# A change to a kernel

A Trainium2 kernel in raw Bass. Each change is traced through the code before it is run; then its result is given, and at the end why.

## The inputs

From the reference program:

~~~python
kernel_name = 'mk_macaron_d1_jaxref_r8_966d9e'
~~~

The reference program's inputs, by name, type and shape:

~~~text
L0_attn_hidden_states: float32 [16, 256, 128]
L0_attn_Wq: float32 [128, 128]
L0_attn_Wk: float32 [128, 128]
L0_attn_Wv: float32 [128, 128]
L0_attn_Wb: float32 [128, 4]
L0_attn_conv_q_w: float32 [128, 4]
L0_attn_conv_k_w: float32 [128, 4]
L0_attn_conv_v_w: float32 [128, 4]
L0_attn_ms_w3: float32 [128, 3]
L0_attn_ms_w15: float32 [128, 15]
L0_attn_ms_w31: float32 [128, 31]
L0_attn_kernel_mix_w: float32 [96, 32]
L0_attn_channel_mixer_w: float32 [128, 128]
L0_attn_fusion_w1: float32 [140, 256]
L0_attn_fusion_b1: float32 [256]
L0_attn_fusion_w2: float32 [256, 12]
L0_attn_fusion_b2: float32 [12]
L0_attn_o_norm_w: float32 [32]
L0_attn_Wo: float32 [128, 128]
L0_ffn_gate_w: float32 [8, 128]
L0_ffn_wi_gate: float32 [8, 512, 128]
L0_ffn_wi_up: float32 [8, 512, 128]
L0_ffn_wo: float32 [8, 128, 512]
~~~

## The kernel

This version passes the check below. Parts that the changes do not touch are left out, as marked.

~~~python
from contextlib import ExitStack
import numpy as np
import concourse.bass as bass
from concourse import mybir
F32 = mybir.dt.float32
F32R = mybir.dt.float32r
BF16 = mybir.dt.bfloat16
U32 = mybir.dt.uint32
ALU = mybir.AluOpType
ACT = mybir.ActivationFunctionType
AX = mybir.AxisListType
P = 128
BATCH, SEQ, D = 16, 256, 128
H, DH = 4, 32
CHUNK = 32
NT = BATCH * SEQ // P
# ... lines 17 to 21 left out
E, TOPK, F = 8, 2, 512
# ... lines 23 to 34 left out
GRP = 8
# ... lines 36 to 43 left out
NGRP = NT // GRP
# ... lines 45 to 89 left out
class Memory:
    def __init__(self, nc, ctx):
        self.nc, self.ctx = nc, ctx
    def sb(self, name, shape, dt=F32):
        return self.ctx.enter_context(self.nc.sbuf_tensor(name, list(shape), dt))
    def ps(self, name, shape, dt=F32):
        return self.ctx.enter_context(self.nc.psum_tensor(name, list(shape), dt))
    def sem(self, name):
        return self.ctx.enter_context(self.nc.semaphore(name))
# ... lines 99 to 208 left out
            last = pool.tensor_tensor(k.lag_lo[:, at, :], self.full[:, at, :], k.lag_hi[:, at, :], ALU.subtract)
            if n + 3 < PASSES:
                yield
        last.then_inc(folded, 1)
        pool.wait_ge(folded, 8)
        yield
class Steps:
    def __init__(self, eng, sem, base=0):
        self.eng, self.sem, self.base, self.n = eng, sem, base, 0
    def done(self, ins):
        self.n += 1
        ins.then_inc(self.sem, 1)
        self.eng.wait_ge(self.sem, self.base + self.n)
def scatter(pool, k, io, j, sent):
    pool.indirect_dma_start(io.queue, bass.IndirectOffsetOnAxis(ap=k.slot[:, j, 1:2], axis=0),
                            k.xn[:, j, :], None, bounds_check=SLOTS - 1, oob_is_err=False).then_inc(sent, 16)
def line_up(pool, k, io, j):
    pool.indirect_dma_start(io.line, bass.IndirectOffsetOnAxis(ap=k.slot[:, j, 0:1], axis=0),
                            k.wide[:, j, :], None, bounds_check=SLOTS - 1, oob_is_err=False).then_inc(k.lined, 16)
def gather(pool, table, index, dst, got):
    pool.indirect_dma_start(dst, None, table, bass.IndirectOffsetOnAxis(ap=index, axis=0)).then_inc(got, 16)
def table_rows(table, g):
    return table[1 + g * GRP * P:1 + (g + 1) * GRP * P, :].rearrange("(n p) d -> p n d", p=P)
def pick_rows(pool, table, k, q, dst, begin, end, got):
    for s in range(begin, end):
        gather(pool, table, k.inv[:, q * CT + s:q * CT + s + 1], dst[:, s, :], got[s] if q % E == 0 else got)
def find_spots(dve, link, place, base, lane):
    link(dve.tensor_scalar(base, place, -(P - 1) / 2.0, ROUND, ALU.add, ALU.add))
    link(dve.tensor_scalar(base, base, -ROUND, None, ALU.add))
    link(dve.tensor_tensor(lane, place, base, ALU.subtract))
def mark_spots(dve, link, k, g, base, lane, by_lane, by_base, spots, marked):
    dve.tensor_tensor(by_lane, bc(k.spots[:, S_LANE:S_LANE + P].unsqueeze(1), [P, GRP, P]),
                      bc(lane.unsqueeze(2), [P, GRP, P]), ALU.is_equal)
    link(dve.tensor_tensor(by_base, bc(k.spots[:, S_BASE:S_BASE + NL].unsqueeze(1), [P, GRP, NL]),
                           bc(base.unsqueeze(2), [P, GRP, NL]), ALU.is_equal))
    dve.tensor_scalar(spots[:, :, 0, :], by_base, k.spots[:, S_ROW:S_ROW + 1], None, ALU.mult)
    dve.tensor_tensor(spots[:, :, 1, :], by_base,
                      bc(k.spots[:, S_TILE + g * GRP:S_TILE + (g + 1) * GRP].unsqueeze(2), [P, GRP, NL]),
                      ALU.mult).then_inc(marked, 1)
def add_up(pool, io, token, src, stored):
    pool.indirect_dma_start(io.out, bass.IndirectOffsetOnAxis(ap=token, axis=0), src, None,
                            bounds_check=NTOK + SPARE - 1, oob_is_err=True, compute_op=ALU.add).then_inc(stored, 16)
def replace(pool, io, token, src, stored):
    pool.indirect_dma_start(io.out, bass.IndirectOffsetOnAxis(ap=token, axis=0), src, None,
                            bounds_check=NTOK + SPARE - 1, oob_is_err=True).then_inc(stored, 16)
def deliver(pool, io, token, src, stored):
    pool.indirect_dma_start(io.token, bass.IndirectOffsetOnAxis(ap=token, axis=0), src, None,
                            bounds_check=NTOK - 1, oob_is_err=False).then_inc(stored, 16)
def route(nc, io, keep, raw):
    k = keep
    with ExitStack() as ctx:
        m = Memory(nc, ctx)
        sem = lambda s: m.sem("r1_" + s)
        sb = lambda s, shape, dt=F32: m.sb("r1_" + s, shape, dt)
        stat, mv = sb("stat", [P, GRP, 6]), sb("mv", [P, GRP, 2])
        std, rstd, offset = sb("std", [P, NT]), sb("rstd", [P, NT]), sb("offset", [P, NT])
        level, spread = sb("level", [P, NT]), sb("spread", [P, NT])
        xT = sb("xT", [P, GRP * P])
        logit = sb("logit", [P, GRP, E])
        top, index = sb("top", [P, NT, 8]), [sb(f"index{i}", [P, GRP, 8], U32) for i in range(2)]
        hot = sb("hot", [P, GRP, TOPK, E], BF16)
        seen = [sb(f"seen{i}", [P, 1, TOPK * E], BF16) for i in range(2)]
        more = sb("more", [P, TOPK * E])
        prod, pos = sb("prod", [P, GRP * TOPK, E]), sb("pos", [P, GRP, TOPK])
        place, valid = sb("place", [P, NT, TOPK]), sb("valid", [P, NT, TOPK])
        warm = sb("warm", [P, 2 * P], BF16)
        gap, ratio, share = sb("gap", [P, NT]), sb("ratio", [P, NT]), sb("share", [P, NT, TOPK])
        base, lane, found = sb("base", [P, GRP]), sb("lane", [P, GRP]), sb("found", [P, NL])
        by_lane, by_base = sb("by_lane", [P, GRP, P], BF16), sb("by_base", [P, GRP, NL], BF16)
        spots = sb("spots", [P, GRP, 2, NL], BF16)
        tri = sb("tri", [P, 2 * P])
        ptr = m.ps("r1_ptr", [P, 2, 512])
        pidle = m.ps("r1_pidle", [P, 512])
        plog = [m.ps(f"r1_plog{i}", [P, 512]) for i in range(2)]
        ppos, plist, pbase = (m.ps("r1_" + n, [P, 512]) for n in ("ppos", "plist", "pbase"))
        chain = sem("chain")
        xgot, cleared, cgot, wiped = [sem(f"xgot{i}") for i in range(NGRP)], sem("cleared"), sem("cgot"), sem("wiped")
        sgot, later = sem("sgot"), sem("later")
        summed, centred = sem("summed"), sem("centred")
        varied, rooted, factored, normed = sem("varied"), sem("rooted"), sem("factored"), sem("normed")
# ... lines 289 to 295 stand in the diff
        block = ctx.enter_context(nc.Block(no_gpsimd_drain=True))
        @block.sync
        def _(sp):
            x = io.x.rearrange("(n p) d -> p n d", p=P)
            def keep_rows(g):
                sp.wait_ge(normed, g + 1)
                sp.dma_start(table_rows(io.table, g), k.xn[:, own(g), :]).then_inc(k.tabled, 16)
            sp.dma_start(k.x[:, own(0), :], x[:, own(0), :]).then_inc(xgot[0], 16)
            sp.dma_start(k.const[:], io.const).then_inc(cgot, 16)
            sp.dma_start(k.gate[:], io.gate).then_inc(cgot, 16)
            sp.dma_start(tri[:], io.tri).then_inc(cgot, 16)
            for g in range(1, NGRP):
                sp.dma_start(k.x[:, own(g), :], x[:, own(g), :]).then_inc(xgot[g], 16)
            sp.wait_ge(wiped, 4)
            clear(sp, io.queue, CLEARS, raw.blank, cleared)
            sp.dma_start(k.spots[:], io.spots).then_inc(sgot, 16)
            load_expert(sp, io, k.w, 0, later)
            for dst, src in raw.mix_loads(io):
                sp.dma_start(dst, src).then_inc(mgot, 16)
            loads = raw.loads(io, k)
            for dst, src in loads:
                sp.dma_start(dst, src).then_inc(later, 16)
            sp.dma_start(io.rows[SLOTS:SLOTS + 1, :], raw.blank[0:1, 0:D]).then_inc(later, 16)
            sp.dma_start(io.table[0:1, :], raw.blank[0:1, 0:ROW]).then_inc(k.tabled, 16)
            keep_rows(0)
            keep_rows(1)
            keep_rows(2)
            keep_rows(3)
            sp.wait_ge(later, 16 * (len(loads) + 2))
        @block.vector
        def _(dve):
            steps = Steps(dve, chain)
            link = steps.done
            def first_statistics():
                dve.wait_ge(xgot[0], 16)
                for j in range(GRP):
                    last = dve.bn_stats(stat[:, j, :], k.x[:, j, :])
                link(last)
                for j in range(GRP):
                    last = dve.bn_aggr(mv[:, j, :], stat[:, j, :])
                last.then_inc(varied, 1)
            def centre():
                dve.wait_ge(summed, 1)
                dve.scalar_tensor_tensor(k.gate[:], plist[:, 0:E], -1.0 / D, k.gate[:], ALU.mult, ALU.add).then_inc(centred, 1)
            def factor(g):
                dve.wait_ge(rooted, g + 1)
                link(dve.reciprocal(rstd[:, own(g)], std[:, own(g)]))
                if g:
                    dve.tensor_tensor(offset[:, own(g)], level[:, own(g)], rstd[:, own(g)], ALU.mult).then_inc(factored, 1)
                else:
                    dve.scalar_tensor_tensor(offset[:, own(g)], mv[:, :, 0], -1.0, rstd[:, own(g)],
                                             ALU.mult, ALU.mult).then_inc(factored, 1)
            def rank(g):
                dve.wait_ge(scored, g + 1)
                link(dve.tensor_copy(logit[:].rearrange("p a b -> p (a b)"), plog[g % 2][:, 0:GRP * E]))
                for j in range(GRP):
                    last = dve.max(top[:, g * GRP + j, :], logit[:, j, :])
                link(last)
                for j in range(GRP):
                    last = dve.max_index(index[g % 2][:, j, :], top[:, g * GRP + j, :], logit[:, j, :])
                last.then_inc(ranked, 1)
            def one_hot(g):
                dve.wait_ge(ranked, g + 1)
                link(dve.tensor_tensor(
                    hot[:], bc(k.const[:, C_IOTA:C_IOTA + E].unsqueeze(1).unsqueeze(1), [P, GRP, TOPK, E]),
                    bc(index[g % 2][:, :, 0:TOPK].unsqueeze(3), [P, GRP, TOPK, E]), ALU.is_equal))
                dve.sem_inc(counted, 1)
            def tally(g):
                link(dve.tensor_reduce(more[:], hot[:].rearrange("p a b c -> p (b c) a"), AX.X, ALU.add))
                link(dve.tensor_tensor(k.count[:], k.count[:], more[:], ALU.add))
                dve.tensor_copy(seen[(g + 1) % 2][:, 0, :], k.count[:])
            def assign(g):
                dve.wait_ge(placed, g + 1)
                link(dve.tensor_tensor(prod[:], ppos[:, 0:GRP * TOPK * E].rearrange("p (a b) -> p a b", b=E),
                                       hot[:].rearrange("p a b c -> p (a b) c"), ALU.mult))
                link(dve.tensor_reduce(pos[:].rearrange("p a b -> p (a b)"), prod[:], AX.X, ALU.add))
                dve.tensor_scalar(valid[:, own(g), :], pos[:], float(CAP), None, ALU.is_lt)
                link(dve.scalar_tensor_tensor(place[:, own(g), :], index[g % 2][:, :, 0:TOPK], float(CAP), pos[:],
                                              ALU.mult, ALU.add))
                link(dve.scalar_tensor_tensor(place[:, own(g), :], place[:, own(g), :], -float(SLOTS), valid[:, own(g), :],
                                              ALU.add, ALU.mult))
                dve.tensor_scalar(k.slot[:, own(g), :], place[:, own(g), :], float(SLOTS), None, ALU.add).then_inc(slotted, 1)
            def mark(g):
                if not g:
                    dve.wait_ge(sgot, 16)
                find_spots(dve, link, place[:, own(g), 0], base[:], lane[:])
                behind(dve, listed, g)
                mark_spots(dve, link, k, g, base[:], lane[:], by_lane[:], by_base[:], spots[:], marked)
            dve.memset(warm[:], 0.0).then_inc(warmed, 1)
            for i, eps in enumerate((LN_EPS, L2_EPS, RMS_EPS)):
                last = dve.memset(k.eps[:, i:i + 1], eps)
            last.then_inc(warmed, 1)
            dve.memset(seen[0][:], 0.0)
            dve.memset(k.slot[:], 0)
            dve.memset(k.xn[:, :, D + 1:ROW], 0.0)
            link(dve.memset(k.count[:], 0.0))
            first_statistics()
            centre()
            dve.wait_ge(cgot, 48)
            dve.tensor_copy(k.upper[:], tri[:, 0:P])
            dve.tensor_copy(k.ones[:], tri[:, P:2 * P])
            dve.tensor_copy(k.xn[:, :, D], k.const[:, C_TOKEN:C_TOKEN + NT])
            factor(0)
            rank(0)
            one_hot(0)
            tally(0)
            rank(1)
            assign(0)
            one_hot(1)
            tally(1)
            factor(1)
            mark(0)
            assign(1)
            rank(2)
            one_hot(2)
            tally(2)
            factor(2)
            mark(1)
            assign(2)
            rank(3)
            factor(3)
            one_hot(3)
            mark(2)
            link(dve.tensor_tensor(gap[:], top[:, :, 1], top[:, :, 0], ALU.subtract))
            dve.tensor_tensor(gap[:], gap[:], rstd[:], ALU.mult).then_inc(gapped, 1)
            assign(3)
            mark(3)
            dve.wait_ge(listed, NGRP)
            link(dve.tensor_copy(found[:], plist[:, 0:NL]))
            dve.tensor_tensor(k.inv[:], found[:], plist[:, NL:2 * NL], ALU.add).then_inc(indexed, 1)
            dve.wait_ge(based, 1)
            dve.tensor_copy(raw.base[:].rearrange("p a b -> p (a b)"), pbase[:, 0:3 * D])
            dve.wait_ge(powered, 1)
            link(dve.tensor_scalar(gap[:], ratio[:], 1.0, None, ALU.add))
            link(dve.reciprocal(share[:, :, 0], gap[:]))
            link(dve.tensor_tensor(share[:, :, 1], share[:, :, 0], ratio[:], ALU.mult))
            dve.scalar_tensor_tensor(k.share[:], share[:], 0.5, valid[:], ALU.mult, ALU.mult)
        @block.scalar
        def _(act):
            def root(g):
                if g:
                    act.wait_ge(squared, g)
                    act.activation(std[:, own(g)], spread[:, own(g)], ACT.Sqrt, bias=k.eps[:, 0:1],
                                   scale=1.0 / D).then_inc(rooted, 1)
                else:
# ... lines 441 to 448 stand in the diff
                    last = act.activation(k.xn[:, j, 0:D], k.x[:, j, :], ACT.Square, bias=level[:, j:j + 1],
                                          accum_out=spread[:, j:j + 1])
                last.then_inc(squared, 1)
            def normalise(g):
                act.wait_ge(factored, g + 1)
                for j in range(g * GRP, (g + 1) * GRP):
                    last = act.activation(k.xn[:, j, 0:D], k.x[:, j, :], ACT.Identity, bias=offset[:, j:j + 1],
                                          scale=rstd[:, j:j + 1])
                last.then_inc(normed, 1)
            def keep(g):
                for n in range(2):
                    act.wait_ge(turned, g * 2 + n + 1)
                    act.activation(xT[:, n * 512:n * 512 + 512], ptr[:, n, :], ACT.Copy).then_inc(evac, 1)
            act.wait_ge(warmed, 2)
            act.activation(ratio[:, 0:3], k.eps[:], ACT.Sqrt)
# ... lines 464 to 480 stand in the diff
        @block.tensor
        def _(pe):
            def turn(g):
                pe.wait_ge(xgot[g], 16)
                for n in range(2):
                    behind(pe, evac, 2 * g + n - 1 if g else 0)
                    for j in range(4):
                        mm = pe.transpose(ptr[:, n, j * P:j * P + P], k.x[:, g * GRP + n * 4 + j, :],
                                          k.const[:, C_ID:C_ID + P])
                    mm.then_inc(turned, 1)
            def score(g):
                if not g:
# ... lines 493 to 507 stand in the diff
                pe.matmul(ppos[:, 0:GRP * TOPK * E], k.upper[:], flat, start=True, stop=False)
                for j in range(GRP - 1):
                    pe.matmul(ppos[:, (j + 1) * TOPK * E:GRP * TOPK * E], k.ones[:],
                              bc(flat[:, j:j + 1, :], [P, GRP - 1 - j, TOPK * E]), start=False, stop=False)
                pe.matmul(ppos[:, 0:GRP * TOPK * E], k.ones[:], bc(seen[g % 2][:], [P, GRP, TOPK * E]),
                          start=False, stop=True).then_inc(placed, 1)
            def list_spots(g):
                pe.wait_ge(marked, g + 1)
                for j in range(GRP):
                    at = g * GRP + j
                    mm = pe.matmul(plist[:, 0:2 * NL], by_lane[:, j, :], spots[:, j, :, :].rearrange("p t a -> p (t a)"),
                                   start=(at == 0), stop=(at == NT - 1))
                mm.then_inc(listed, 1)
            pe.wait_ge(warmed, 1)
            for _ in range(24):
                pe.matmul(pidle[:, 0:2 * P], warm[:, 0:P], warm[:], start=True, stop=True)
            pe.wait_ge(cgot, 48)
            pe.matmul(plist[:, 0:E], tri[:, P:2 * P], k.gate[:], start=True, stop=True).then_inc(summed, 1)
            keep_clock(pe, k, pidle, 4)
            for g in range(2):
# ... lines 528 to 543 stand in the diff
            count(2)
            keep_clock(pe, k, pidle, 12)
            list_spots(2)
            count(3)
# ... lines 548 to 554 stand in the diff
        def _(pool):
            pool.memset(raw.blank[:], 0.0).then_inc(wiped, 1)
            pool.memset(raw.mixT[:], 0.0).then_inc(wiped, 1)
            pool.memset(raw.w1s[:], 0.0).then_inc(wiped, 1)
            pool.memset(raw.w1t[:], 0.0).then_inc(wiped, 1)
            pool.wait_ge(cleared, 16 * CLEARS)
            for j in range(EARLY):
                if j % GRP == 0:
                    pool.wait_ge(normed, j // GRP + 1)
                    pool.wait_ge(slotted, j // GRP + 1)
                scatter(pool, k, io, j, k.queued[0])
            pool.wait_ge(indexed, 1)
            pool.wait_ge(k.tabled, 16 * (NGRP + 1))
            pick_rows(pool, io.table, k, 0, first_rows(k, ROW), 0, OPEN_TILES, k.first)
        return range(chain.num, listed.num + 1)
def first_rows(k, width):
    return k.first_rows[:, 0:CT * width].rearrange("p (s d) -> p s d", d=width)
def keep_clock(pe, k, bank, count):
    ident = k.const[:, C_ID:C_ID + P].bitcast(BF16)
    for _ in range(count):
        pe.matmul(bank[:, 0:2 * P], ident[:, 0:P], ident, start=True, stop=True)
def clear_part(sp, table, n, blank, done):
    flat = table.rearrange("(p r) d -> p (r d)", p=P)
    step = blank.shape[1]
    end = min((n + 1) * step, flat.shape[1])
    sp.dma_start(flat[:, n * step:end], blank[:, 0:end - n * step]).then_inc(done, 16)
def clear(sp, table, parts, blank, done):
    flat = table.rearrange("(p r) d -> p (r d)", p=P)
    size = flat.shape[1] // parts
    for n in range(parts):
        sp.dma_start(flat[:, n * size:(n + 1) * size], blank[:, 0:size]).then_inc(done, 16)
def load_expert(sp, io, w, e, got):
    sp.dma_start(w[:].rearrange("p a b -> p (a b)"), io.wexp[bass.ds(e * P, P), :]).then_inc(got, 16)
def experts(nc, io, keep, name, raw=None, spent=None):
    k = keep
    with ExitStack() as ctx:
        m = Memory(nc, ctx)
        sem = lambda s: m.sem(f"{name}_{s}")
        sb = lambda s, shape, dt=F32: m.sb(f"{name}_{s}", shape, dt)
        w = [k.w, sb("expert1", [P, 3, F])]
        width = ROW if raw else WIDE
        xs = [first_rows(k, width)] + [sb(f"xs{i}", [P, CT, width])[:] for i in range(1, NX)]
        token = sb("token", [P, TOPK * E, CT], U32)
        factor = None if raw else sb("factor", [P, TOPK * E, CT])
        xhi, xlo = ([sb(f"x{n}{i}", [P, CAP], F32R) for i in range(2)] for n in ("hi", "lo"))
        whi, wlo = ([sb(f"w{n}{i}", [P, 2, F], F32R) for i in range(2)] for n in ("hi", "lo"))
        sg = [sb(f"sg{i}", [P, HALF]) for i in range(2)]
        hid = [sb(f"hid{i}", [P, FT, CAP]) for i in range(2)]
        NR = 4
        rows = [sb(f"rows{i}", [P, CT, D]) for i in range(NR)]
        pt, po = m.ps(f"{name}_pt", [P, 2, 512]), m.ps(f"{name}_po", [P, 2, 512])
        pg = [m.ps(f"{name}_pg{i}", [P, 512]) for i in range(2)]
        pu = [m.ps(f"{name}_pu{i}", [P, 512]) for i in range(2)]
        wgot, dgot = [sem(f"wgot{i}") for i in range(2)], [sem(f"dgot{i}") for i in range(2)]
        xgot = [sem(f"xgot{i}") for i in range(NX)]
        picked = k.picked
        turned, evac, gued, silued, hidden = sem("turned"), sem("evac"), sem("gued"), sem("silued"), sem("hidden")
        rounded, wsplit, xsplit = sem("rounded"), sem("wsplit"), sem("xsplit")
        if raw:
            folded, blanked, emptied = sem("folded"), sem("blanked"), sem("emptied")
        downed, rready, indexed = sem("downed"), sem("rready"), sem("indexed")
        stored = [[sem(f"stored{i}") for i in range(NR)], k.delivered] if raw else k.stored
        first = k.first if raw else [sem(f"opened{i}") for i in range(2)]
        FIRST_PART = OPEN_TILES * P
        queued = k.queued[0 if raw else 1]
        block = ctx.enter_context(nc.Block(no_gpsimd_drain=True))
        NQ = TOPK * E
        NB = 2 * FT
        DOWN_AT = (2, 3, 4, 5, 6)
        ROWS_AT = lambda q: (2, 4) if q else (6, 7)
        TURN_AT = lambda q: 1 if q else 5
        REST_AT = 1
        SPLIT_AT = (3, 5)
        EVAC_AT = (3, 4, 5, 6, 7)
        LAST = NQ - 1
        LINE_PARTS = 4
        LINED = E if raw else 1
        SENT_WITH = (0, 0, 0, 1, 3, 3, 3, 4)
        FETCHED_WITH = (3, 3, 3, 3, 3, 1, 0, 0)
        BY_TOKEN = (1,) if raw else (0, 1)
# ... lines 635 to 723 left out
        def _(pe):
            def turn(q, part):
                if q >= LINED:
                    pe.wait_ge(xgot[q % NX], rows_got(q))
                elif q:
                    pe.wait_ge(picked[q % NX], rows_got(q))
                behind(pe, xsplit, 2 * q - 1 + part if q else 0)
                for s in range(OPEN_TILES if part else 0, CT if part else OPEN_TILES):
                    if not q and (raw or s in (0, OPEN_TILES)):
                        pe.wait_ge(first[s if raw else part], 16)
                    at = s % OPEN_TILES * P
                    mm = pe.transpose(pt[:, part, at:at + P], rows_of(q)[:, s, 0:D], k.const[:, C_ID:C_ID + P])
                    if s == OPEN_TILES - 1 or s == CT - 1:
                        mm.then_inc(turned, 1)
                    if raw and not q and not part:
                        keep_clock(pe, k, pu[1], 3)
            def down(tile):
                q, s = divmod(tile, CT)
                par = q % 2
                if s == 0:
                    pe.wait_ge(hidden, NB * q + (NB if q < LAST else FT))
                    behind(pe, dgot[par], 16 * (q // 2))
                if q == LAST and s == 2:
                    pe.wait_ge(hidden, NB * q + NB)
                behind(pe, rready, tile - 1)
# ... lines 749 to 752 left out
            def gate_up(q, n):
                par = q % 2
                c, f = divmod(n, FT)
                behind(pe, hidden, NB * q + n - 1)
# ... lines 757 to 763 left out
            if not raw:
                keep_clock(pe, k, pu[1], 96)
            turn(0, 0)
            keep_clock(pe, k, pu[1], 4 if raw else 10)
            for q in range(NQ):
                pe.wait_ge(wsplit, 2 * q + 2)
                for n in range(NB):
# ... lines 771 to 773 left out
                    if not q and n == REST_AT:
                        turn(0, 1)
                    if n == TURN_AT(q) and q + 1 < NQ:
                        turn(q + 1, 0)
                        turn(q + 1, 1)
# ... lines 779 to 785 left out
        def _(act):
            def high_rows(q, part):
                act.wait_ge(turned, 2 * q + part + 1)
                cols = slice(FIRST_PART, CAP) if part else slice(0, FIRST_PART)
                act.activation(xhi[q % 2][:, cols], pt[:, part, 0:cols.stop - cols.start], ACT.Copy).then_inc(evac, 1)
            def high(q, i):
# ... lines 792 to 794 left out
                act.activation(whi[par][:, i, :], w[par][:, i, :], ACT.Copy).then_inc(rounded, 1)
# ... lines 796 to 926 left out
def behind(eng, sem, value):
    if value > 0:
        eng.wait_ge(sem, value)
def substitute(eng, link, nmat, inv, prod, first, last, left=0, right=CHUNK):
    for j in range(max(first, left), last):
        own = slice(left, min(j + 1, right))
# ... lines 933 to 938 left out
def attention(nc, io, keep, spent):
    k = keep
# ... lines 941 to 947 left out
    with ExitStack() as ctx:
        m = Memory(nc, ctx)
        sem = lambda s: m.sem("a_" + s)
# ... lines 951 to 1013 left out
        projected, bprojected, silued, tanhed, squared, sumsq, measured = (
            sem(n) for n in ("projected", "bprojected", "silued", "tanhed", "squared", "sumsq", "measured"))
# ... lines 1016 to 1029 left out
        rvaried, rrooted, rnormed, rturned, revac, scored, read_scores = (
            sem(n) for n in ("rvaried", "rrooted", "rnormed", "rturned", "revac", "scored", "read_scores"))
# ... lines 1032 to 1049 left out
        def _(sp):
# ... lines 1051 to 1067 left out
            for a in range(NGRP):
# ... lines 1069 to 1074 left out
                for half in range(HALVES):
                    behind(sp, zdone, 6 * a + 3 * half - 1)
# ... lines 1077 to 1087 left out
        def _(pool):
            def fetch(a, first=0, last=GRP):
                behind(pool, combined, a)
# ... lines 1091 to 1172 left out
        def _(pe):
            ident = k.const[:, C_ID:C_ID + P]
            def turn(a, halves=(0, 1)):
                for b in halves:
                    if a or b:
                        pe.wait_ge(normed, a + 1)
                    else:
                        pe.wait_ge(half_normed, 1)
                    behind(pe, zkept, 6 * (a - 1) + 3 - b if a else 0)
                    for j in range(4):
                        mm = pe.transpose(pz[:, b, j * P:j * P + P], k.xn[:, a * GRP + b * 4 + j, 0:D], ident)
                    mm.then_inc(turned, 1)
# ... lines 1185 to 1191 left out
            def keys(a, at, count):
                for i in range(at, min(at + count, KEYS)):
                    if i < 24:
                        b, step = divmod(i, 12)
                        if i == 6 and not a:
                            turn(0, (1,))
                        if i == 12 and not a:
                            keep_clock(pe, k, pp[:, 0, :], 3)
# ... lines 1200 to 1217 left out
                return min(at + count, KEYS)
            def values(a, at, count):
                for i in range(at, min(at + count, VALUES)):
# ... lines 1221 to 1227 left out
                return min(at + count, VALUES)
            def scales(q, at, count):
                a, half = divmod(q, 2)
                for i in range(at, min(at + count, SCALES)):
# ... lines 1232 to 1257 left out
                return min(at + count, SCALES)
            def lengths(a, b):
                pe.wait_ge(squared, 2 * a + b + 1)
                if not b:
                    behind(pe, mskept, 2 * a - 1)
# ... lines 1263 to 1269 left out
            def turn_values(g, half):
                if half:
                    pe.wait_ge(vkept, 2 * g + 1)
                else:
                    behind(pe, posread, g)
# ... lines 1275 to 1277 left out
            def gram(a, j):
                if not a:
                    pe.wait_ge(silued, 4)
                elif j == 0:
                    pe.wait_ge(silued, UNITS * a + 4)
                    behind(pe, ukept, 2 * a)
                    behind(pe, wkept, 2 * a)
# ... lines 1285 to 1295 left out
            def solve(g, half):
# ... lines 1297 to 1299 left out
                else:
# ... lines 1301 to 1303 left out
                    behind(pe, oscaled, 2 * g)
                    behind(pe, crossed, 2 * g)
# ... lines 1306 to 1335 left out
            def update(g, n):
                if n:
                    pe.wait_ge(subbed, 7 * g + n)
                else:
                    pe.wait_ge(ukept, 2 * g + 1)
                    behind(pe, okept, 2 * g)
                    behind(pe, crossed, 2 * g - 1)
# ... lines 1343 to 1369 left out
            def channels(q):
# ... lines 1371 to 1374 left out
                else:
                    behind(pe, okept, q - 1)
# ... lines 1377 to 1445 left out
            def route_score(r, first=0, last=GRP):
# ... lines 1447 to 1453 left out
                if last == GRP:
                    mm.then_inc(scored, 1)
# ... lines 1456 to 1466 left out
            def idle(g, count):
                if g == NGRP - 1:
                    keep_clock(pe, k, pz[:, 1, :], count)
            def stage(g):
# ... lines 1471 to 1518 left out
                filler = lambda count: scales(2 * a, part, count) if ahead else 0
# ... lines 1520 to 1548 left out
                if g + 2 < NGRP:
                    turn(g + 2)
# ... lines 1551 to 1566 left out
            keep_clock(pe, k, pp[:, 0, :], 56)
            turn(0, (0,))
            keep_clock(pe, k, pp[:, 0, :], 9)
# ... lines 1570 to 1580 left out
        def _(dve):
# ... lines 1582 to 1607 left out
            def normalise(a, mv, std, rstd, rooted, normed, first=0, end=GRP):
                dve.wait_ge(rooted, a + 1)
                if not first:
                    link(dve.reciprocal(rstd[:], std[:]))
                for j in range(first, end):
                    last = dve.tensor_scalar(k.xn[:, a * GRP + j, 0:D], tile(a, j), mv[:, j, 0:1], rstd[:, j:j + 1],
                                             ALU.subtract, ALU.mult)
                if end == GRP:
                    last.then_inc(normed, 1)
# ... lines 1617 to 1726 left out
            def means(q):
# ... lines 1728 to 1731 left out
                behind(dve, meanturned, q)
# ... lines 1733 to 1784 left out
            def pick(r):
                dve.wait_ge(scored, r + 1)
# ... lines 1787 to 1797 left out
            def one_hot(r):
# ... lines 1799 to 1803 left out
                if r + 1 < NGRP:
                    link(dve.tensor_reduce(more[:], hot[:].rearrange("p a b c -> p (b c) a"), AX.X, ALU.add))
                    link(dve.tensor_tensor(k.count[:], k.count[:], more[:], ALU.add))
                    link(dve.tensor_copy(seen[(r + 1) % 2][:, 0, :], k.count[:]))
# ... lines 1808 to 1847 left out
            def odd(g, n):
                a, r = g + 1, g - 1
                ahead, here, past, later = a < NGRP, g >= 0, r >= 0, g + 2 < NGRP
                if past and n == 0:
                    normalise(r, rmv, rstd1, rrstd, rrooted, rnormed)
# ... lines 1853 to 1887 left out
                if later and here and n == 5:
                    normalise(g + 2, mv, std, rstd, rooted, normed)
# ... lines 1890 to 1955 left out
            link(dve.memset(k.count[:], 0.0))
# ... lines 1957 to 1980 left out
        def _(act):
# ... lines 1982 to 1989 left out
            def normalise_rows(a):
                act.wait_ge(leveled, 1)
                for j in range(GRP):
                    last = act.activation(k.xn[:, a * GRP + j, 0:D], k.x[:, a * GRP + j, :], ACT.Identity,
                                          bias=offset[:, j:j + 1], scale=rstd[:, j:j + 1])
                last.then_inc(normed, 1)
            def high_rows(a, b):
                act.wait_ge(turned, 2 * a + b + 1)
                act.activation(xhi[a % 2][:, 2 * b:2 * b + 2, PAD:PAD + SEQ],
                               pz[:, b, :].rearrange("p (s l) -> p s l", s=2), ACT.Copy).then_inc(xhigh, 1)
            by_seq = lambda ap, b: ap[:, :, 2 * b:2 * b + 2, :].rearrange("p n s c -> p s n c")
            bank = lambda b: pz[:, b, :].rearrange("p (s n c) -> p s n c", s=2, n=NCH)
            def silu_keys(a, b):
                act.wait_ge(projected, UNITS * a + b + 1)
                if not b:
                    behind(act, kkept, a)
                act.activation(by_seq(kq[:, 1, :, :, :], b), bank(b), ACT.Silu).then_inc(silued, 1)
            def tanh_betas(a, b):
                act.wait_ge(bprojected, 2 * a + b + 1)
                raw = low[:].rearrange("p a b -> p (a b)").rearrange("p (n s c) -> p n s c", n=NCH, s=SEQS)
                act.activation(by_seq(raw, b), bank(b), ACT.Tanh, scale=0.5).then_inc(tanhed, 1)
# ... lines 2011 to 2017 left out
            def silu_queries(a, b):
# ... lines 2019 to 2022 left out
                behind(act, sumsq, 2 * a + b)
                act.activation(sq[:], part[:, :, 2 * b:2 * b + 2, :], ACT.Square).then_inc(squared, 1)
            def silu_values(a, unit):
                b = 1 - unit
                act.wait_ge(projected, UNITS * a + unit + 5)
                if not unit:
                    behind(act, vready, a)
                act.activation(by_seq(v32, b), bank(b), ACT.Silu).then_inc(silued, 1)
                act.wait_ge(silued, UNITS * a + unit + 5)
                act.activation(vhi[:, 2 * b:2 * b + 2, LAGS - 1:LAGS - 1 + SEQ].rearrange("p s (n c) -> p s n c", n=NCH),
                               by_seq(v32, b), ACT.Copy).then_inc(vhigh, 1)
            def keep_values(g, half):
                act.wait_ge(vturned, 2 * g + half + 1)
                if not half:
                    behind(act, mixed, 2 * g)
                act.activation(v[:, half * HCH:half * HCH + HCH, :].rearrange("p n d -> p (n d)"), pp[:, 0, :],
                               ACT.Copy).then_inc(vkept, 1)
# ... lines 2040 to 2043 left out
            def keep_u(g, half):
                act.wait_ge(solved, 2 * g + half + 1)
                for i, part in enumerate(halves_of(g, U_AT(g))):
                    n = half * HCH + i * (HCH // 2)
                    last = act.activation(u[:, n:n + HCH // 2, :, :].rearrange("p n s d -> p (n s) d"), part, ACT.Copy)
                last.then_inc(ukept, 1)
            def keep_part(q, kind, first, end, delay):
                head, at = slice(first * DH, end * DH), q % 2 * HCH
                raw = pz[head, 0 if kind == Z_NEAR else 1, :].rearrange("p (s n c) -> p n s c", s=SEQS, n=HCH)
                last = act.activation(z[kind][head, at:at + HCH, :, delay:], raw[:, :, :, 0:CHUNK - delay], ACT.Copy)
                if delay:
                    over = HCH - q % 2
                    last = act.activation(z[kind][head, at + 1:at + over + 1, :, 0:delay],
                                          raw[:, 0:over, :, CHUNK - delay:], ACT.Copy)
                return last
            def keep_apart(q):
                act.wait_ge(zdone, 3 * q + 1)
                behind(act, chaned, q)
# ... lines 2062 to 2064 left out
            def keep_stacked(q):
                act.wait_ge(zdone, 3 * q + 2)
                behind(act, chaned, q)
# ... lines 2068 to 2070 left out
            def keep_near(q):
                act.wait_ge(zdone, 3 * q + 3)
                behind(act, chaned, q)
                keep_part(q, Z_NEAR, ROWS - 1, ROWS, SPILL)
                keep_part(q, Z_NEAR, 0, ROWS - 1, 0).then_inc(zkept, 1)
            def keep_scales(q):
                act.wait_ge(chaned, q + 1)
                behind(act, mixed, q - 2)
                act.activation(ms[q % 3][:].rearrange("p n d -> p (n d)"), pp[:, 1, :], ACT.Copy).then_inc(mskept, 1)
            def keep_means(q):
                act.wait_ge(meanturned, q + 1)
                behind(act, hidden, 2 * q)
                act.activation(meanT[:].rearrange("p n s c -> p (n s c)"), pp[0:STACK, 1, :], ACT.Copy,
                               scale=1.0 / DH).then_inc(meankept, 1)
            def gelu(q, f):
                act.wait_ge(hidden, 2 * q + f + 1)
                behind(act, gated, q)
                behind(act, scored, q // 2)
# ... lines 2089 to 2098 left out
            def root_mix(q):
                act.wait_ge(summed, q + 1)
                act.activation(ors[:], oss[:], ACT.Sqrt, bias=k.eps[:, 2:3], scale=1.0 / DH).then_inc(orooted, 1)
            def keep_mixture(q):
                act.wait_ge(oturned, q + 1)
                behind(act, done, q)
                act.activation(oT[:].rearrange("p s n c -> p n s c"),
                               mixback[q % 2].rearrange("p (n s c) -> p n s c", n=HCH, s=SEQS),
                               ACT.Copy).then_inc(okept, 1)
# ... lines 2108 to 2110 left out
            def route_keep(r, half):
                act.wait_ge(rturned, 2 * r + half + 1)
                bank = pz[:, 0, :] if r == NGRP - 1 and not half else pp[:, 0, :]
                act.activation(x2T[:, half * 512:half * 512 + 512], bank, ACT.Copy).then_inc(revac, 1)
# ... lines 2115 to 2209 left out
            for j in range(OWN):
                rest = act.activation(k.xn[:, last * GRP + j, 0:D], k.x[:, last * GRP + j, :], ACT.Identity,
                                      bias=offset[:, j:j + 1], scale=rrstd[:, j:j + 1])
            rest.then_inc(rnormed, 1)
            route_power(last)
class Kept:
    def __init__(self, m):
# ... lines 2217 to 2228 left out
        self.count = m.sb("count", [P, TOPK * E])
# ... lines 2230 to 2245 left out
class Dram:
    def __init__(self, nc, arrays):
# ... lines 2248 to 2253 left out
        self.tri = given("tri")
# ... lines 2255 to 2266 left out
def program(nc, io):
    with ExitStack() as ctx:
        keep = Kept(Memory(nc, ctx))
        with ExitStack() as first:
            raw = Raw(Memory(nc, first))
            spent = route(nc, io, keep, raw)
            spent = experts(nc, io, keep, "e1", raw, spent)
        attention(nc, io, keep, spent)
        experts(nc, io, keep, "e2")
# ... lines 2276 to 2284 left out
def layouts(inputs):
# ... lines 2286 to 2289 left out
    out = {
        "x": at("hidden_states").reshape(BATCH * SEQ, D),
        "const": shape_constants(), "tri": count_constants(), "spots": spot_constants(),
# ... lines 2293 to 2314 left out
~~~

## The check

Each version is built for the chip and then run in the instruction-level simulator with its race detector on. The run must end, and the outputs must be finite and agree with the reference within bounds. A version can fail by a data race, a semaphore race, a deadlock, NaN or inf, wrong values, a read of memory that it has not written, or a refusal by the build. The simulator fills memory that was never written with NaN and refuses most reads of bytes that still belong to an earlier tile.

## Change 1, to the kernel above

~~~diff
--- before.py
+++ after.py
@@ -289,7 +289,7 @@
         turned, evac, scored, gapped, powered = (sem(n) for n in ("turned", "evac", "scored", "gapped", "powered"))
         ranked, counted, placed, slotted = sem("ranked"), sem("counted"), sem("placed"), sem("slotted")
         mgot, based, warmed, indexed = sem("mgot"), sem("based"), sem("warmed"), sem("indexed")
-        totalled, levelled, squared = sem("totalled"), sem("levelled"), sem("squared")
+        levelled, squared = sem("levelled"), sem("squared")
         marked, listed = sem("marked"), sem("listed")
         def own(g):
             return slice(g * GRP, (g + 1) * GRP)
@@ -441,8 +441,8 @@
                     act.wait_ge(varied, 1)
                     act.activation(std[:, own(g)], mv[:, :, 1], ACT.Sqrt, bias=k.eps[:, 0:1]).then_inc(rooted, 1)
             def squares(g):
-                act.wait_ge(totalled, g)
-                act.activation(level[:, own(g)], pbase[:, 3 * D:3 * D + GRP], ACT.Copy,
+                act.wait_ge(scored, g + 1)
+                act.activation(level[:, own(g)], plog[g % 2][:, GRP * E:GRP * E + GRP], ACT.Copy,
                                scale=-1.0 / D).then_inc(levelled, 1)
                 act.wait_ge(levelled, g)
                 for j in range(g * GRP, (g + 1) * GRP):
@@ -464,17 +464,17 @@
             keep(0)
             root(0)
             keep(1)
+            keep(2)
             normalise(0)
             squares(1)
             root(1)
-            keep(2)
-            normalise(1)
+            keep(3)
             squares(2)
             root(2)
-            keep(3)
-            normalise(2)
+            normalise(1)
             squares(3)
             root(3)
+            normalise(2)
             normalise(3)
             act.wait_ge(gapped, 1)
             act.activation(ratio[:], gap[:], ACT.Exp).then_inc(powered, 1)
@@ -493,15 +493,15 @@
                     pe.wait_ge(centred, 1)
                 pe.wait_ge(evac, 2 * g + 2)
                 behind(pe, ranked, g - 1)
+                if g > 2:
+                    pe.wait_ge(levelled, g - 2)
+                if g:
+                    for j in range(GRP):
+                        pe.matmul(plog[g % 2][:, GRP * E + j:GRP * E + j + 1], xT[:, j * P:j * P + P], tri[:, P:P + 1],
+                                  start=True, stop=True)
                 for j in range(GRP):
                     mm = pe.matmul(plog[g % 2][:, j * E:j * E + E], xT[:, j * P:j * P + P], k.gate[:], start=True, stop=True)
                 mm.then_inc(scored, 1)
-                if g:
-                    behind(pe, levelled, g - 1)
-                    for j in range(GRP):
-                        mm = pe.matmul(pbase[:, 3 * D + j:3 * D + j + 1], xT[:, j * P:j * P + P], tri[:, P:P + 1],
-                                       start=True, stop=True)
-                    mm.then_inc(totalled, 1)
             def count(g):
                 pe.wait_ge(counted, g + 1)
                 flat = hot[:].rearrange("p a b c -> p a (b c)")
@@ -528,16 +528,14 @@
                 turn(g)
                 keep_clock(pe, k, pidle, 4)
                 score(g)
-            keep_clock(pe, k, pidle, 6)
+            turn(2)
             count(0)
-            turn(2)
+            score(2)
             keep_clock(pe, k, pidle, 4)
-            score(2)
+            count(1)
             turn(3)
             keep_clock(pe, k, pidle, 6)
-            count(1)
             list_spots(0)
-            keep_clock(pe, k, pidle, 6)
             score(3)
             keep_clock(pe, k, pidle, 6)
             list_spots(1)
@@ -548,7 +546,6 @@
             keep_clock(pe, k, pidle, 10)
             list_spots(3)
             pe.wait_ge(mgot, 16 * H)
-            pe.wait_ge(levelled, NGRP - 1)
             raw.mix(pe, k, pbase).then_inc(based, 1)
             keep_clock(pe, k, pidle, 18)
         @block.gpsimd
~~~

### Trace

1. The diff, in order.
 - The semaphore `totalled` is dropped from `route`.
 - `squares(g)` waits `scored >= g+1` and reads `plog[g % 2]` columns 64..71 instead of `pbase` columns 384..391.
 - ACT order becomes keep 0, root 0, keep 1, keep 2, normalise 0, squares 1, root 1, keep 3, squares 2, root 2, normalise 1, squares 3, root 3, normalise 2, normalise 3.
 - `score(g)` writes the sums into `plog` before the logits, with a `levelled` wait for g = 3 only.
 - PE order becomes turn 2, count 0, score 2, count 1, turn 3, list 0, score 3, list 1, then count 2, list 2, count 3, list 3.
 - The `levelled` wait before `raw.mix` is removed.

2. `totalled`. Its only incrementer and its only waiter are both removed in the diff. The returned `range(chain.num, listed.num + 1)` still has both named ends. One semaphore fewer leaves no dangling name.

3. Operands of the new sums. `tri[:, P:P + 1]` is the column used before; PE waits `cgot >= 48` before the first score. `xT` is covered by `evac >= 2g+2`. Output columns 64..71 of a 512-column fp32 bank fit. For g = 0 no sums are written, and `squares(0)` is never called, so no unwritten column is read.

4. Do the later logit matmuls with `start=True` destroy the sums? The Trainium skill's PSUM page says that the first-matmul flag clears bits over the bank and not data. Each of these matmuls is a complete group on its own columns. The sums stay, and matmuls complete in program order, so `scored` on the last logit matmul covers both column ranges.

5. Is `xT`, a single buffer, overwritten early by the moved keeps? `keep(2)` waits `turned >= 5` and then 6. `turn(2)` sits behind `score(1)` on PE, so all readers of the old `xT` have completed when `turned` reaches 5. `keep(3)` waits 7 and 8, behind `score(2)`. The sums are now read inside the same `score`, ahead of those turns. This is ordered.

6. `ptr`. `turn(2)` waits `evac >= 3` for half 0 and 4 for half 1, which are the two increments of `keep(1)`. `turn(3)` waits 5 and 6, from `keep(2)`. Each half is drained before it is rewritten.

7. Reuse of `plog` by PE. `score(2)` writes `plog[0]` after `ranked >= 1`, hence after the copy in `rank(0)`; ACT never read that bank for g = 0. `score(3)` writes `plog[1]` after `ranked >= 2` and `levelled >= 1`. The first `levelled` increment comes from `squares(1)`, the only ACT reader of that bank's old sums. PE against both readers is closed.

8. Deadlock, by hand.
 - ACT: keep 0 and 1, then `keep(2)` needs `turn(2)`, which needs `evac >= 4` and `xgot[2]`. Neither depends on a later ACT entry.
 - PE: `count(0)` needs `one_hot(0)`, which needs only `rank(0)`. `score(2)` needs evac 6 and ranked 1. `count(1)` needs `one_hot(1)`, after `assign(0)` with placed 1 from `count(0)`.
 - ACT: `keep(3)` needs `turn(3)`, after `count(1)`. DVE reaches `one_hot(1)` without root 1.
 - DVE: `factor(1)` needs root 1, preceded by squares 1 with scored 2. `assign(1)` needs placed 2. `rank(2)` needs scored 3. `factor(2)` needs root 2, preceded by `keep(3)` and `squares(2)`.
 - PE: `list_spots(0)` needs marked 1 from `mark(0)`. `score(3)` needs evac 8, ranked 2 and levelled 1. `list_spots(1)` needs marked 2 from `mark(1)`, which needs listed 1. `count(2)` needs counted 3.
 - The last trip: `squares(3)` needs scored 4 and sits after `normalise(1)` with factored 2. `factor(3)` then gets rooted 4, `one_hot(3)` feeds `count(3)`, `mark(2)` feeds `list_spots(2)`, and `mark(3)` follows `assign(3)`.
 No cycle appears.

9. Scratch use of `k.xn`. `squares(g)` writes group g before `normalise(g)` for g = 1, 2, 3 in the new order. `normed` still counts groups 0, 1, 2, 3 in order, so `keep_rows` and the scatter waits keep their meaning. `level` is waited by `levelled >= g`, with counts 1, 2, 3.

10. `pbase` now has no reader before `raw.mix`. The removed wait protected only the ACT read that has moved. DVE reads the bank after `based`. Nothing is left open.

11. Two readers of one `plog` bank. DVE runs `dve.wait_ge(scored, g + 1)`, then `tensor_copy(logit..., plog[g % 2][:, 0:GRP * E])`. ACT runs `act.wait_ge(scored, g + 1)`, then `activation(level..., plog[g % 2][:, GRP * E:GRP * E + GRP])`. Columns 0..63 and 64..71 lie in the same 2 KiB bank, on all 128 partitions and so all four quadrants. Before the change the ACT read was in `pbase` and the DVE read in `plog`, two different banks.

12. Does anything order those two reads? For g = 1, ACT arrives after `normalise(0)`, which waits `factored >= 1`; that increment precedes `rank(0)` and says nothing of `rank(1)`. DVE reaches `rank(1)` through `tally(0)`, with no ACT wait; `factor(1)` follows it. For g = 2, ACT's latest tie is `turned` 8 through `count(1)`, ahead of `rank(2)` on DVE. DVE's latest tie is rooted 2. For g = 3, ACT waits only factored 2 and scored 4, while `rank(3)` follows `factor(2)` with rooted 3. So no trip is ordered in either direction.

13. Does a pair of reads matter? The Trainium skill's PSUM page states that ScalarE read against VectorE read on one bank and quadrant raises `PSUM_COLLISION` even on disjoint columns, and mostly returns wrong data. Both engines can be released by the same `scored` increment. The check counts a bank conflict as a race; whether its detector includes read pairs is not visible in the printed lines.

14. Weighing. Deadlock, buffer reuse and values close. The one open place is step 12: unordered ACT and DVE reads of `plog[g % 2]` for g = 1, 2, 3. It is present on every schedule as missing order, and is expected to be reported as a PSUM bank conflict. The remaining doubt is a detector that ignores two reads, in which case the version would pass.

Verdict before the run: it fails with a data race (chance of passing: 44 in 100).

### Result

The version failed with a data race.

~~~text
PsumBankConflict: PSUM bank conflict (core 0): Activation READ(r1_plog1) and the earlier DVE READ(r1_plog1) both use PSUM bank 4, partitions 0-31, and nothing orders them: the earlier instruction is DVE instruction #52 and engine Activation is only synchronized with DVE instructions through #30.
Prior Instruction I-169 : DVE TensorCopy wait:S[r1_scored]>=2 out=[dt.float32@r1_logit_set:[[64, 128], [1, 64]]] in=[dt.float32@r1_plog1_set:[[512, 128], [1, 64]]]  update:S[r1_chain]++1
Current Instruction I-399 : ACT Activation wait:S[r1_scored]>=2 out=[dt.float32@r1_level_set+8:[[32, 128], [1, 8]]] in=[dt.float32@r1_plog1_set+64:[[512, 128], [1, 8]], 0, -0.0078125, 0] func=ActivationFunctionType.Copy  update:S[r1_levelled]++1
~~~

## Trying a fix

Step 12, its g = 1 trip: I-169 is the copy in `rank(1)`, I-399 the `level` read in `squares(1)`, both released by `r1_scored` at 2 on `plog[1]`, bank 4. ACT must wait for `ranked`, which follows the copy and serves all three trips.

~~~diff
--- before.py
+++ after.py
@@ -442,5 +442,5 @@
                     act.activation(std[:, own(g)], mv[:, :, 1], ACT.Sqrt, bias=k.eps[:, 0:1]).then_inc(rooted, 1)
             def squares(g):
-                act.wait_ge(scored, g + 1)
+                act.wait_ge(ranked, g + 1)
                 act.activation(level[:, own(g)], plog[g % 2][:, GRP * E:GRP * E + GRP], ACT.Copy,
                                scale=-1.0 / D).then_inc(levelled, 1)
~~~

`ranked` at g + 1 follows both the DVE copy and its `scored` wait, so reader order and the sums are covered. The new risk is a cycle: `rank(2)` needs rooted 2 and `rank(3)` rooted 3, each issued before the matching `squares`, while PE needs only levelled 1 for `score(3)`. No cycle appears. The wait also puts `root(2)` after the rooted wait of `factor(1)`. A hidden fault in the left-out lines remains possible. Chance of passing: 89 in 100.

The patched version passed the check.

The pass confirms that waiting for `ranked` removes the conflict and brings no cycle; the patched version was not run on a chip. The patch cures the fault and keeps the change. It orders somewhat more than the conflict asks, since `ranked` also follows the `max` and `max_index` instructions, which do not read PSUM. "ACT must wait for `ranked`" is too strong: `rank(g)` could instead wait `levelled >= g` before its copy for g > 0, which was not run.

## Why change 1 failed

The deciding rule is that of the Trainium skill's PSUM page: two engines on one bank and quadrant collide, reads against reads and disjoint columns included. Before the change the sums lay in `pbase`, so the two engines read different banks. A chip can be harmed, since one increment releases both reads: if they overlap, error 1004 and wrong data are likely (not run).

The trace in hindsight. Steps 11 to 13 decided it: the same bank, no order between ACT and DVE, and a rule that covers two reads. The first result settles the doubt in steps 13 and 14: the detector does count a pair of reads. The trips g = 2 and g = 3 are argued from the code, since the message reports only g = 1; the patched version orders all three with one line and passed. Steps 11 and 12 rested on no left-out line, and step 13 left the detector's scope open.

To carry over. When a result is moved into a PSUM bank and quadrant that another engine also accesses, check that something orders the two engines' accesses with each other, reads against reads included; a shared wait on the producer and disjoint columns do not.
